# A change to a kernel

A Trainium2 kernel in raw Bass. Each change is traced through the code before it is run; then its result is given, and at the end why.

## The kernel

This version passes the check below. Parts that the changes do not touch are left out, as marked.

~~~python
import concourse.bass as bass
from concourse import mybir
from contextlib import ExitStack
FP32 = mybir.dt.float32
BF16 = mybir.dt.bfloat16
I32 = mybir.dt.int32
ALU = mybir.AluOpType
ACT = mybir.ActivationFunctionType
AX = mybir.AxisListType.X
class Chain:
    def __init__(self, engine, sem):
        self.engine, self.sem, self.base, self.k, self.closed = engine, sem, 0, 0, True
    def turn(self, i, per):
        if self.closed:
            self.start, self.closed = self.base, False
        self.at, self.k, self.per = i * per + self.start, 0, per
        return self
    def straight(self):
        self.start = self.at = self.base
        self.k, self.per, self.closed = 0, None, False
        return self
    def link(self, instruction):
        self.k += 1
        instruction.then_inc(self.sem, 1)
        self.engine.wait_ge(self.sem, self.at + self.k)
    def publish(self, instruction, sem, count):
        instruction.then_inc(sem, 1)
        self.engine.wait_ge(sem, count)
    def done(self, turns):
        assert self.per in (None, self.k), (self.k, self.per)
        self.base, self.closed = self.start + turns * self.k, True
def first_then_rest(engine, turns, body):
    body(0)
    with engine.Fori(1, turns) as i:
        body(i)
def gps_layer_kernel(nc, x, src, dst, gnn_w, gnn_al, gnn_ar, mix_wqkv, mix_mem, mix_wout, mix_bout,
                     mix_gout, mix_gpre, wr, br, ln_g, ln_b, w1, b1, w2, b2, out):
    P = 128
    N, D = x.shape
    E = src.shape[0]
    NT = (N + P - 1) // P
    LAST = N - (NT - 1) * P
    HEADS, HD = gnn_al.shape[1], gnn_al.shape[2]
    HP = HD + 1
    KC = D // P
    EP = 125
    EC = E // EP
# ... lines 48 to 54 stand in the diff
    assert TURNS <= P
    NSLOT = NG * G
    COLBITS = 13
    assert NT * P <= 1 << COLBITS
    PADCOL = NT * P - 1
    PADREC = (P << COLBITS) + PADCOL
    TW = HEADS * HP + 6
    SK = 10
    STURNS = EC // SK
    assert SK * STURNS == EC
    MH, MD, MM = mix_mem.shape[1], mix_mem.shape[2], mix_mem.shape[3]
    HID = MH * MD
    QW = 3 * HID
    NE, FH = w1.shape[0], w1.shape[2]
# ... lines 69 to 74 stand in the diff
    top = ExitStack()
    def sem(name):
        return top.enter_context(nc.semaphore(name))
    def sb(stack, name, shape, dt=FP32):
        return stack.enter_context(nc.sbuf_tensor(name, shape, dt))
    def pb(stack, name, shape, dt=FP32):
        return stack.enter_context(nc.psum_tensor(name, shape, dt))
    with top:
        X = sb(top, "X", [P, NT, D])
        ident = sb(top, "ident", [P, P])
        identb = sb(top, "identb", [P, P], BF16)
        iota_row = sb(top, "iota_row", [P, P])
        iota_i = sb(top, "iota_i", [P, 1], I32)
        iota_p = sb(top, "iota_p", [P, 1])
        ones = sb(top, "ones", [P, P])
        hl = sb(top, "hl", [P, NT, HEADS])
        start_row = sb(top, "start_row", [P, NT])
        block_of = sb(top, "block_of", [1, NG], I32)
        acc = sb(top, "acc", [P, NT, HEADS * HP])
# ... lines 94 to 96 left out
def binning_and_nodes(nc, v):
    P, N, D, E, NT, LAST, HEADS, HD, HP, KC = (v[k] for k in ("P", "N", "D", "E", "NT", "LAST", "HEADS", "HD", "HP", "KC"))
    EP, EC, G, NG, NSLOT, COLBITS, PADREC, SK, STURNS, TW = (v[k] for k in ("EP", "EC", "G", "NG", "NSLOT", "COLBITS", "PADREC", "SK", "STURNS", "TW"))
    MH, MD, MM, HID, QW, BIG, LN_EPS = (v[k] for k in ("MH", "MD", "MM", "HID", "QW", "BIG", "LN_EPS"))
    X, ident, identb, iota_row, iota_i, iota_p, ones, hl, start_row, block_of, acc = (v[k] for k in ("X", "ident", "identb", "iota_row", "iota_i", "iota_p", "ones", "hl", "start_row", "block_of", "acc"))
    sem, sb, pb, slots, table = v["sem"], v["sb"], v["pb"], v["slots"], v["table"]
    x = v["x"]
    LG = G.bit_length() - 1
    PAIR = MM
    with ExitStack() as s:
# ... lines 107 to 113 left out
        bin_f, mask, scan, rank = (edge_list(n) for n in range(3, 7))
        part = edge_list(0)
        counts = sb(s, "counts", [EP, NT])
        before = sb(s, "before", [EP, NT])
# ... lines 118 to 124 left out
        giota = sb(s, "giota", [NT, NG])
        reached = giota
        padrec = sb(s, "padrec", [P, NSLOT // P], I32)
        block_f = sb(s, "block_f", [1, NG])
        sl, sc, sd, spe, sdv, sfill = (sem(n) for n in ("edges_loaded", "constants_made", "list_chain", "counts_summed", "counts_ready", "slots_filled"))
        x_loaded = sem("x_loaded")
        with ExitStack() as s2:
            ps_before = pb(s2, "ps_before", [EP, 512])
            ps_total = pb(s2, "ps_total", [P, 512])
            ps_col = pb(s2, "ps_col", [P, 512])
            ps_block = pb(s2, "ps_block", [P, 512])
# ... lines 136 to 144 left out
            def _(act):
# ... lines 146 to 149 left out
                act.dma_start(X[0:LAST, NT - 1, :], x[(NT - 1) * P:N, :]).then_inc(x_loaded, 16)
                act.wait_ge(x_loaded, 16 * ((NT - 1 + 7) // 8 + 1))
            @block.gpsimd
            def _(pool):
# ... lines 154 to 156 left out
                pool.iota(giota[:], pattern=[[1, NG]], base=0, channel_multiplier=0, allow_small_or_imprecise_dtypes=True).then_inc(sc, 1)
# ... lines 158 to 161 left out
            def _(dve):
                c = Chain(dve, sd)
# ... lines 164 to 166 left out
                c.link(dve.tensor_copy(iota_p[:], iota_i[:]))
                c.link(dve.tensor_scalar(ident[:], iota_row[:], iota_p[:], None, ALU.is_equal))
                c.link(dve.tensor_copy(identb[:], ident[:]))
                c.link(dve.tensor_scalar(tri[:], iota_row[:], iota_p[:], None, ALU.is_gt))
                c.link(dve.tensor_single_scalar(bins_i, rows_i, 7, ALU.logical_shift_right))
                c.link(dve.tensor_copy(bin_f, bins_i))
                c.link(dve.tensor_scalar(bins_i, rows_i, P - 1, COLBITS, ALU.bitwise_and, ALU.logical_shift_left))
# ... lines 174 to 215 left out
            def _(pe):
# ... lines 217 to 223 left out
                pe.matmul(ps_block[0:1, 0:NG], ones[0:NT, 0:1], reached[:], start=True, stop=True).then_inc(spe, 1)
        nodes(nc, {**v, **locals()})
def nodes(nc, v):
    P, N, D, E, NT, LAST, HEADS, HD, HP, KC = (v[k] for k in ("P", "N", "D", "E", "NT", "LAST", "HEADS", "HD", "HP", "KC"))
    EP, EC, G, NG, NSLOT, COLBITS, PADREC, SK, STURNS, TW = (v[k] for k in ("EP", "EC", "G", "NG", "NSLOT", "COLBITS", "PADREC", "SK", "STURNS", "TW"))
    MH, MD, MM, HID, QW, BIG, LN_EPS = (v[k] for k in ("MH", "MD", "MM", "HID", "QW", "BIG", "LN_EPS"))
    X, ident, identb, iota_row, iota_i, iota_p, ones, hl, acc = (v[k] for k in ("X", "ident", "identb", "iota_row", "iota_i", "iota_p", "ones", "hl", "acc"))
    sem, sb, pb, slots, table, records, qkv = (v[k] for k in ("sem", "sb", "pb", "slots", "table", "records", "qkv"))
    GW = HEADS * HD
    with ExitStack() as s:
# ... lines 234 to 296 left out
        S = {n: sem(n) for n in names}
# ... lines 298 to 300 left out
        def _(sp):
            def turn(i, u):
                if not isinstance(i, int) or i > 0:
                    sp.wait_ge(S[f"scattered{u}"], i * 16 * SK)
                j = i * 2 + u
                sp.dma_start(staged[:, u, :, :], records[:, :, bass.ds(j * SK, SK)]).then_inc(S[f"records_staged{u}"], 16)
# ... lines 307 to 314 left out
        def _(pool):
            def turn(i, u):
                pool.wait_ge(S[f"records_staged{u}"], (i + 1) * 16)
                pool.sem_inc(S["records_taken"], 1)
                for k in range(SK):
                    pool.indirect_dma_start(slots, bass.IndirectOffsetOnAxis(staged[:, u, 0, k:k + 1], 0),
                                            staged[:, u, 1, k:k + 1], None).then_inc(S[f"scattered{u}"], 16)
# ... lines 322 to 329 left out
        def _(act):
# ... lines 331 to 353 left out
            def tile(i, u):
                t = i * 2 + u
                later = not isinstance(i, int) or i > 0
# ... lines 357 to 361 left out
                act.activation(xnt[:, u, :, :], ps_t[u][:], ACT.Copy).then_inc(S["xnt_ready"], 1)
# ... lines 363 to 365 left out
                act.activation(h_raw[:, u, :], ps_g[u][:, 0:GW], ACT.Copy).then_inc(S["h_copied"], 1)
                act.activation(qkv[:, bass.ds(t, 1), 0:QW].rearrange("p a c -> p (a c)"), ps_q[u][:, 0:QW], ACT.Copy,
                               scale=rms[:, bass.ds(t, 1)]).then_inc(S["qkv_kept"], 1)
# ... lines 369 to 376 left out
            act.activation(qkv[:, :, 0:HID], qkv[:, :, 0:HID], ACT.Exp).then_inc(S["q_exp"], 1)
            act.wait_ge(S["k_shifted"], 1)
            act.activation(mem_e, mem_k, ACT.Exp, bias=kmax[:, 1:2]).then_inc(S["mem_ready"], 1)
            def ktile_exp(i, u):
# ... lines 381 to 383 left out
                act.activation(ktile[:, u, :], qkv[:, bass.ds(t, 1), HID:2 * HID].rearrange("p a c -> p (a c)"), ACT.Exp).then_inc(S["k_exp"], 1)
# ... lines 385 to 389 left out
            def mix_tile(i, u):
# ... lines 391 to 394 left out
                act.activation(qt[:, u, :], ps_t[u][:, 0, :], ACT.Copy).then_inc(S["q_t_kept"], 1)
                act.wait_ge(S["mixed"], t + 1)
                act.activation(junk, ps_g[u][:, 0:D], ACT.Square, accum_out=n2[:, bass.ds(t, 1)]).then_inc(S["act_chain"], 1)
                act.activation(qkv[:, bass.ds(t, 1), HID:HID + D].rearrange("p a c -> p (a c)"), ps_g[u][:, 0:D], ACT.Copy).then_inc(S["mix_kept"], 1)
# ... lines 399 to 414 left out
        def _(dve):
# ... lines 416 to 442 left out
            for h in range(MH):
                ins = dve.tensor_scalar(blockm[:, h * MD:(h + 1) * MD], p5.to_broadcast([P, MD]), float(h), MD ** -0.5, ALU.is_equal, ALU.mult)
# ... lines 445 to 447 left out
            def tile(i, u):
                t = i * 2 + u
                later = not isinstance(i, int) or i > 0
# ... lines 451 to 464 left out
                for n in range(2):
                    ins = dve.tensor_tensor(prod[:, n * GW:(n + 1) * GW].rearrange("p (h c) -> p h c", h=HEADS), row_tile[:, u, :, 0:HD],
# ... lines 467 to 507 left out
            c.link(dve.tensor_tensor(res3, hr3, parts[:, :, 0:4], ALU.subtract))
            c.link(dve.tensor_copy(parts[:, :, 4:8], res3))
            c.link(dve.tensor_tensor(res3, res3, parts[:, :, 4:8], ALU.subtract))
# ... lines 511 to 520 left out
            def q_tile(i, u):
                t = i * 2 + u
                if not isinstance(i, int) or i > 0:
                    dve.wait_ge(S["q_t"], t - 1)
                sums = qsum[:, bass.ds(t * MH, MH)].unsqueeze(2).broadcast_to([P, MH, MD])
# ... lines 526 to 536 left out
            with dve.Fori(0, NT) as t:
                c.turn(t, 2)
# ... lines 539 to 544 left out
        def _(pe):
            def transposes(t, u):
                pe.wait_ge(S["normed"], t + 1)
                for k in range(KC):
                    ins = pe.transpose(ps_t[u][:, k, :], xn[:, u, k * P:(k + 1) * P], ident[:])
                ins.then_inc(S["transposed"], 1)
            def products(t, u):
# ... lines 552 to 554 left out
                for k in range(KC):
                    ins = pe.matmul(ps_q[u][:, 0:QW], xnt[:, u, k, :], w_all[:, k, GW:GW + QW], start=(k == 0), stop=(k == KC - 1))
                ins.then_inc(S["projected"], 1)
            def tile(i, u):
                t = i * 2 + u
                if not isinstance(i, int) or i > 0:
# ... lines 561 to 578 left out
            def context(i, u):
                t = i * 2 + u
                pe.wait_ge(S["k_exp"], t + 1)
                pe.matmul(ps_c[:, 0:HID + 1], ktile[:, u, :], qkv[:, bass.ds(t, 1), 2 * HID:3 * HID + 1].rearrange("p a c -> p (a c)"),
                          start=False, stop=isinstance(i, int) and t == NT - 1).then_inc(S["k_used"], 1)
# ... lines 584 to 593 left out
            pe.wait_ge(S["wc_kept"], 1)
            def mix_tile(i, u):
                t = i * 2 + u
                if not isinstance(i, int) or i > 0:
                    pe.wait_ge(S["q_t_kept"], t - 1)
                    pe.wait_ge(S["mix_kept"], t - 1)
                pe.wait_ge(S["q_scaled"], t + 1)
                pe.transpose(ps_t[u][:, 0, :], qs[:, u, :], ident[:]).then_inc(S["q_t"], 1)
                pe.wait_ge(S["q_t_kept"], t + 1)
                pe.matmul(ps_g[u][:, 0:D], qt[:, u, :], wc, start=True, stop=False)
                pe.matmul(ps_g[u][:, 0:D], ones[0:1, :], bout[0:1, :], start=False, stop=True).then_inc(S["mixed"], 1)
            def mix_pair(i):
                mix_tile(i, 0)
                mix_tile(i, 1)
# ... lines 608 to 615 stand in the diff
    TILES = UN * GT
    MAIN = TURNS // 16 * 16
    with ExitStack() as s:
        rank_t = sb(s, "rank_t", [TURNS, UN * G], BF16)
        columns = sb(s, "columns", [P, TURNS, TILES], I32)
        rank_e = sb(s, "rank_e", [P, TURNS, TILES])
        maxima = sb(s, "maxima", [P, NT, HEADS])
        pick = sb(s, "pick", [3 * HEADS, HEADS, P], BF16)
        with ExitStack() as s2:
            packed = sb(s2, "packed", [TURNS, UN * G], I32)
            packed_f = sb(s2, "packed_f", [TURNS, UN * G])
            shifted = sb(s2, "shifted", [TURNS, UN * G], I32)
            flat = sb(s2, "flat", [P, TURNS, TILES], I32)
            head_no = sb(s2, "head_no", [3 * HEADS, HEADS, P])
            part_i = sb(s2, "part_i", [P, 1], I32)
            part_f = sb(s2, "part_f", [P, 1])
            ps = [pb(s2, f"ps_slots{i}", [P, 512]) for i in range(UN)]
# ... lines 633 to 635 left out
            def _(sp):
                view = slots.rearrange("(i c) o -> i (c o)", i=TURNS)
                sp.dma_start(packed[0:MAIN, :], view[0:MAIN, :]).then_inc(loaded, 16)
                sp.dma_start(packed[MAIN:TURNS, :], view[MAIN:TURNS, :]).then_inc(loaded, 16)
            @block.gpsimd
            def _(pool):
                pool.iota(head_no[:], pattern=[[1, HEADS], [0, P]], base=0, channel_multiplier=0, allow_small_or_imprecise_dtypes=True).then_inc(made, 1)
                pool.memset(maxima[:], -BIG)
                pool.memset(acc[:], 0.0).then_inc(made, 1)
            @block.vector
            def _(dve):
                c = Chain(dve, chain)
# ... lines 648 to 651 left out
                c.link(dve.tensor_scalar(pick[:], head_no[:], part_f[0:3 * HEADS, :], None, ALU.is_equal))
                dve.wait_ge(loaded, 32)
                dve.tensor_copy(packed_f[:], packed[:]).then_inc(ready, 1)
                c.link(dve.tensor_single_scalar(shifted[:], packed[:], COLBITS, ALU.logical_shift_right))
                c.link(dve.tensor_copy(rank_t[:], shifted[:]))
                for u in range(UN):
                    dve.wait_ge(turned, u + 1)
                    c.link(dve.tensor_copy(flat[:, :, u * GT:(u + 1) * GT].rearrange("p i k -> p k i"),
                                           ps[u][:, 0:GT * TURNS].rearrange("p (k i) -> p k i", k=GT)))
                c.link(dve.tensor_single_scalar(columns[:], flat[:], (1 << COLBITS) - 1, ALU.bitwise_and))
                c.link(dve.tensor_single_scalar(flat[:], flat[:], COLBITS, ALU.logical_shift_right))
                c.link(dve.tensor_copy(rank_e[:], flat[:]))
                c.done(1)
            @block.tensor
            def _(pe):
                pe.wait_ge(ready, 1)
                for u in range(UN):
                    for k in range(GT):
                        ins = pe.transpose(ps[u][:, k * TURNS:(k + 1) * TURNS], packed_f[:, (u * GT + k) * P:(u * GT + k + 1) * P],
                                           ident[0:TURNS, 0:TURNS])
                    ins.then_inc(turned, 1)
# ... lines 673 to 719 stand in the diff
                    wait(pool, f"indices_staged{u}", i * 16 + 16)
                    wait(pool, "summed", (i - 1) * UN + u + 1)
# ... lines 722 to 825 stand in the diff
                c.link(dve.reciprocal(den, den))
                c.link(dve.tensor_tensor(a4[:, :, :, 0:HD], a4[:, :, :, 0:HD], den.unsqueeze(3).broadcast_to([P, NT, HEADS, HD]), ALU.mult))
                x4 = X[:, :, :].rearrange("p t (h c) -> p t h c", h=HEADS)
                c.link(dve.tensor_tensor(x4, x4, a4[:, :, :, 0:HD], ALU.add))
# ... lines 830 to 837 stand in the diff
                    g = i * UN + u
                    wait(pe, f"gathered{u}", i * 16 * GT + 16 * GT)
                    wait(pe, "logits_t_kept", g)
# ... lines 841 to 879 stand in the diff
    sem, sb, pb = v["sem"], v["sb"], v["pb"]
    w1, w2, wr, br, b1, b2, ln_g, ln_b, out = (v[k] for k in ("w1", "w2", "wr", "br", "b1", "b2", "ln_g", "ln_b", "out"))
    SG = 256
    ST = SG // P
    EG = (2 * NT * P + NE * (SG - 1)) // SG
    EG += EG % 2
    in_slots = nc.dram_tensor("in_slots", [EG * SG, D], FP32).ap()
    out_slots = nc.dram_tensor("out_slots", [EG * SG, D], FP32).ap()
    with ExitStack() as s:
        mean1, rstd1, mean2, rstd2 = (sb(s, n, [P, NT]) for n in ("mean1", "rstd1", "mean2", "rstd2"))
        slot_of = sb(s, "slot_of", [P, NT, 2])
        weight = sb(s, "weight", [P, NT, 2])
        expert_of = sb(s, "expert_of", [1, EG], I32)
# ... lines 893 to 895 left out
        with ExitStack() as s2:
# ... lines 897 to 915 left out
            ps_u = [pb(s2, f"ps_u{i}", [P, 512]) for i in range(2)]
            ps_l = [pb(s2, f"ps_l{i}", [P, 512]) for i in range(2)]
            ps_w = pb(s2, "ps_w", [P, 512])
            ps_s = pb(s2, "ps_s", [P, 512])
# ... lines 920 to 925 left out
            def _(sp):
# ... lines 927 to 934 left out
                rows = in_slots.shape[0]
                assert rows % P == 0
                n = 0
                for r in range(0, rows, FILL):
                    m = min(FILL, rows - r)
# ... lines 940 to 949 left out
            def _(act):
# ... lines 951 to 954 left out
                def tile(i, u):
                    t = i * 2 + u
                    act.wait_ge(S["u_turned"], t + 1)
                    if not isinstance(i, int) or i > 0:
                        act.wait_ge(S["logits_done"], t - 1)
                    act.activation(ut[:, u, :, :], ps_u[u][:, 0:D].rearrange("p (k c) -> p k c", k=KC), ACT.Copy).then_inc(S["ut_kept"], 1)
# ... lines 961 to 967 left out
                act.activation(prob[:], prob[:], ACT.Exp).then_inc(S["prob_made"], 1)
            @block.vector
            def _(dve):
                c = Chain(dve, S["f_chain"])
                def moments(mean, rstd, n):
                    c.link(dve.tensor_tensor(mean, stats[:, :, 1], stats[:, :, 4], ALU.add))
                    c.link(dve.tensor_tensor(rstd, stats[:, :, 1], stats[:, :, 4], ALU.subtract))
# ... lines 975 to 989 left out
                def tile(i, u):
                    t = i * 2 + u
                    later = not isinstance(i, int) or i > 0
# ... lines 993 to 1038 left out
                for e in range(NE):
                    ins = dve.tensor_tensor_scan(pos[:, :, e], rest[:, :, e], rest[:, :, e], before[:, e:e + 1], ALU.add, ALU.max)
# ... lines 1041 to 1053 left out
            def _(pe):
# ... lines 1055 to 1058 left out
                def tile(i, u):
# ... lines 1060 to 1063 left out
                    for k in range(KC):
                        ins = pe.transpose(ps_u[u][:, k * P:(k + 1) * P], u_tile[:, u, k * P:(k + 1) * P], ident[:])
                    ins.then_inc(S["u_turned"], 1)
# ... lines 1067 to 1078 left out
        with ExitStack() as s2:
# ... lines 1080 to 1085 left out
            def _(dve):
                def tile(i, u):
# ... lines 1088 to 1091 left out
                    dve.tensor_scalar(u_tile[:, u, :], X[:, tt, :].rearrange("p a c -> p (a c)"), mean1[:, tt], rstd1[:, tt],
                                      ALU.subtract, ALU.mult).then_inc(S["d_normed"], 1)
# ... lines 1094 to 1097 left out
                    dve.tensor_scalar(v_tile[:, u, :], u_tile[:, u, :], mean2[:, tt], rstd2[:, tt], ALU.subtract, ALU.mult).then_inc(S["d_ready"], 1)
# ... lines 1099 to 1117 left out
        with ExitStack() as s2:
# ... lines 1119 to 1130 left out
            def turns(engine, step):
                def turn(i):
                    step(i, 0)
                    step(i, 1)
                turn(0)
                with engine.Fori(1, EG // 2 - 1) as i:
                    turn(i)
                turn(EG // 2 - 1)
            def wait(engine, name, value):
                if not isinstance(value, int) or value > 0:
                    engine.wait_ge(S[name], value)
# ... lines 1142 to 1146 left out
            def _(sp):
                def step(i, u):
                    g = i * 2 + u
                    e = sp.value_load(expert_of[0:1, bass.ds(g, 1)], min_val=0, max_val=NE - 1)
                    wait(sp, "x_turned", g - 1)
                    sp.sem_inc(S["sp_passed"], 1)
                    sp.dma_start(slot_in[:, u, :, :], in_view[:, bass.ds(g, 1), :, :].rearrange("p a j c -> p (a j) c")).then_inc(S[f"slots_in{u}"], 16)
                    wait(sp, "hidden_done", (g - 1) * FC)
                    sp.sem_inc(S["sp_passed"], 1)
                    sp.dma_start(w1_sb[:, u, :, :], w1_view[:, bass.ds(e, 1), :, :].rearrange("p a k f -> p (a k) f")).then_inc(S[f"w1_in{u}"], 16)
                    wait(sp, "out_done", g - 1)
                    sp.sem_inc(S["sp_passed"], 1)
                    sp.dma_start(w2_sb[:, u, :, :], w2_view[:, bass.ds(e, 1), :, :].rearrange("p a k c -> p (a k) c")).then_inc(S[f"w2_in{u}"], 16)
                turns(sp, step)
            @block.scalar
            def _(act):
                def step(i, u):
                    g = i * 2 + u
                    e = act.value_load(expert_of[0:1, bass.ds(g, 1)], min_val=0, max_val=NE - 1)
                    wait(act, "x_turned", g + 1)
                    wait(act, "hidden_done", (g - 1) * FC)
                    for k in range(KC):
                        ins = act.activation(xt[:, u, k, :], ps_x[u][:, k, :], ACT.Identity, bias=gains[:, 1, bass.ds(e * KC + k, 1)],
                                             scale=gains[:, 0, bass.ds(e * KC + k, 1)])
                    ins.then_inc(S["xt_made"], 1)
                    wait(act, "out_done", g - 1)
                    for f in range(FC):
                        wait(act, "hidden_done", g * FC + f + 1)
                        act.activation(hid[:, u, f, :], ps_h[f % 2][:, 0:SG], ACT.Gelu, bias=b1t[:, bass.ds(e * FC + f, 1)]).then_inc(S["gelu_done"], 1)
                turns(act, step)
            @block.vector
            def _(dve):
                def step(i, u):
                    g = i * 2 + u
                    wait(dve, f"slots_out{u}", i * 16)
                    wait(dve, "out_done", g + 1)
                    dve.tensor_scalar(slot_out[:, u, :, :], ps_y[u][:], 1.0, None, ALU.mult).then_inc(S["out_kept"], 1)
                turns(dve, step)
            @block.gpsimd
            def _(pool):
                def step(i, u):
                    g = i * 2 + u
                    wait(pool, "out_kept", g + 1)
                    pool.dma_start(out_view[:, bass.ds(g, 1), :, :].rearrange("p a j c -> p (a j) c"), slot_out[:, u, :, :]).then_inc(S[f"slots_out{u}"], 16)
# ... lines 1191 to 1194 left out
            def _(pe):
                def turn_slots(i, u):
                    wait(pe, f"slots_in{u}", i * 16 + 16)
                    wait(pe, "xt_made", i * 2 + u - 1)
                    for k in range(KC):
                        for j in range(ST):
                            ins = pe.transpose(ps_x[u][:, k, j * P:(j + 1) * P], slot_in[:, u, j, k * P:(k + 1) * P], ident[:])
                    ins.then_inc(S["x_turned"], 1)
                turn_slots(0, 0)
                def step(i, u):
                    g = i * 2 + u
                    e = pe.value_load(expert_of[0:1, bass.ds(g, 1)], min_val=0, max_val=NE - 1)
                    wait(pe, f"w1_in{u}", i * 16 + 16)
                    wait(pe, "xt_made", g + 1)
                    for f in range(FC):
                        wait(pe, "gelu_done", g * FC + f - 1)
                        for k in range(KC):
                            ins = pe.matmul(ps_h[f % 2][:, 0:SG], w1_sb[:, u, k, f * P:(f + 1) * P], xt[:, u, k, :], start=(k == 0), stop=(k == KC - 1))
                        ins.then_inc(S["hidden_done"], 1)
                    if not isinstance(g, int) or g + 1 < EG:
                        turn_slots(i + (u + 1) // 2, (u + 1) % 2)
                    wait(pe, f"w2_in{u}", i * 16 + 16)
                    wait(pe, "out_kept", g - 1)
                    wait(pe, "gelu_done", g * FC + FC)
                    for j in range(ST):
                        for f in range(FC):
                            pe.matmul(ps_y[u][:, j, :], hid[:, u, f, j * P:(j + 1) * P], w2_sb[:, u, f, :], start=(f == 0), stop=False)
                        ins = pe.matmul(ps_y[u][:, j, :], ones[0:1, :], b2row[0:1, bass.ds(e * D, D)], start=False, stop=True)
                    ins.then_inc(S["out_done"], 1)
                turns(pe, step)
        with ExitStack() as s2:
            CB = 4
# ... lines 1227 to 1231 left out
            TURNS = NT // CB
            def wait(engine, name, value):
                if not isinstance(value, int) or value > 0:
                    engine.wait_ge(S[name], value)
            def turns(engine, step):
                def turn(i):
                    for u in range(CB):
                        step(i, u)
                first_then_rest(engine, TURNS, turn)
                for u in range(NT - TURNS * CB):
                    step(TURNS, u)
            @block.scalar
            def _(act):
                def step(i, u):
                    wait(act, f"c_in{u}", i * 32)
                    act.activation(slot_tile[:, u, :], slot_of[:, bass.ds(i * CB + u, 1), :].rearrange("p a c -> p (a c)"), ACT.Copy).then_inc(S[f"c_staged{u}"], 1)
# ... lines 1248 to 1250 left out
                def step(i, u):
                    wait(pool, f"c_staged{u}", i + 1)
                    wait(pool, "combined", (i - 1) * CB + u + 1)
                    pool.sem_inc(S["c_taken"], 1)
                    for n in range(2):
                        pool.indirect_dma_start(y[:, u, n, :], None, out_slots, bass.IndirectOffsetOnAxis(slot_tile[:, u, n:n + 1], 0)).then_inc(S[f"c_in{u}"], 16)
# ... lines 1257 to 1259 left out
                def step(i, u):
                    t = i * CB + u
                    xt_ = X[:, bass.ds(t, 1), :].rearrange("p a c -> p (a c)")
                    wait(dve, f"c_in{u}", i * 32 + 32)
                    dve.scalar_tensor_tensor(xt_, y[:, u, 0, :], weight[:, bass.ds(t, 1), 0], xt_, ALU.mult, ALU.add).then_inc(S["c_chain"], 1)
                    dve.wait_ge(S["c_chain"], t + 1)
                    dve.scalar_tensor_tensor(xt_, y[:, u, 1, :], weight[:, bass.ds(t, 1), 1], xt_, ALU.mult, ALU.add).then_inc(S["combined"], 1)
                turns(dve, step)
            @block.sync
            def _(sp):
# ... lines 1270 to 1276 left out
                sp.dma_start(out[(NT - 1) * P:N, :], X[0:LAST, NT - 1, :]).then_inc(S["stored"], 16)
# ... lines 1278 to 1299 left out
~~~

## The check

Each version is built for the chip and then run in the instruction-level simulator with its race detector on. The run must end, and the outputs must be finite and agree with the reference within bounds. A version can fail by a data race, a semaphore race, a deadlock, NaN or inf, wrong values, a read of memory that it has not written, or a refusal by the build. The simulator fills memory that was never written with NaN and refuses most reads of bytes that still belong to an earlier tile.

## Change 1, to the kernel above

~~~diff
--- before.py
+++ after.py
@@ -48,7 +48,7 @@
     assert EP * EC == E
     GT = 4
     G = GT * P
-    UN = 4
+    UN = 6
     NG = (E + NT * (G - 1)) // G
     TURNS = (NG + UN - 1) // UN
     NG = TURNS * UN
@@ -69,6 +69,7 @@
     FC = FH // P
     FT = 4
     BIG = 1e30
+    FAR = 2.0 ** 100
     LN_EPS = 1e-5
     slots = nc.dram_tensor("slots", [NSLOT, 1], I32).ap()
     table = nc.dram_tensor("table", [NT * P, TW], FP32).ap()
@@ -608,8 +609,8 @@
             first_then_rest(pe, NT // 2, mix_pair)
             mix_tile(NT // 2, 0)
 def attention(nc, v):
-    P, N, D, NT, HEADS, HD, HP, G, GT, NG, UN, TURNS, COLBITS, TW, BIG = (v[k] for k in (
-        "P", "N", "D", "NT", "HEADS", "HD", "HP", "G", "GT", "NG", "UN", "TURNS", "COLBITS", "TW", "BIG"))
+    P, N, D, NT, HEADS, HD, HP, G, GT, NG, UN, TURNS, COLBITS, TW, BIG, FAR = (v[k] for k in (
+        "P", "N", "D", "NT", "HEADS", "HD", "HP", "G", "GT", "NG", "UN", "TURNS", "COLBITS", "TW", "BIG", "FAR"))
     X, ident, identb, iota_row, iota_i, iota_p, ones, hl, block_of, acc = (v[k] for k in (
         "X", "ident", "identb", "iota_row", "iota_i", "iota_p", "ones", "hl", "block_of", "acc"))
     sem, sb, pb, slots, table = v["sem"], v["sb"], v["pb"], v["slots"], v["table"]
@@ -673,47 +674,54 @@
         with ExitStack() as s2:
             indices = sb(s2, "indices", [P, UN, GT], I32)
             rows = sb(s2, "rows", [P, UN, GT, TW])
+            far = sb(s2, "far", [P, 2, G], BF16)
             in_row_t = sb(s2, "in_row_t", [P, 2, G])
-            not_row = sb(s2, "not_row", [P, 2, G], BF16)
             in_row = sb(s2, "in_row", [P, 2, GT, P])
             logits_t = sb(s2, "logits_t", [3 * HEADS, 2, G], BF16)
+            masked = sb(s2, "masked", [P, HEADS, G], BF16)
             largest = sb(s2, "largest", [P, HEADS])
             bound = sb(s2, "bound", [P, HEADS])
             row_side = sb(s2, "row_side", [P, 2, 2 * HEADS])
-            delta = sb(s2, "delta", [P, 2, HEADS])
-            scale = sb(s2, "scale", [P, 2, HEADS])
+            delta = sb(s2, "delta", [P, 3, HEADS])
+            scale = sb(s2, "scale", [P, 3, HEADS])
             logit = sb(s2, "logit", [P, GT, HEADS])
-            ps_max = pb(s2, "ps_max", [P, HEADS, G])
+            far_off = sb(s2, "far_off", [P, 1])
+            ps_pick = pb(s2, "ps_pick", [P, HEADS, G])
             ps_rank = pb(s2, "ps_rank", [P, G])
-            ps_edge = pb(s2, "ps_edge", [P, 512])
-            ps_sum = pb(s2, "ps_sum", [P, 512])
-            ps_lt = pb(s2, "ps_lt", [3 * HEADS, 2 * G], BF16)
+            ps_sum = pb(s2, "ps_sum", [P, 2, 512])
+            ps_shared = pb(s2, "ps_shared", [P, 512])
+            ps_lt = ps_shared[0:3 * HEADS, 0:G // 2].bitcast(BF16)
+            ps_edge = ps_shared[:, G // 2:G // 2 + GT * 2 * HEADS]
             names = ([f"indices_staged{u}" for u in range(UN)] + [f"gathered{u}" for u in range(UN)] +
-                     ["indices_taken", "staging_passed", "rank_broadcast", "in_row_t_made", "not_row_made", "in_row_made", "logits_turned", "logits_t_kept",
-                      "masked", "largest_found", "attention_chain", "row_side_made", "delta_made", "scale_made", "edge_side_done",
-                      "logit_made", "exp_made", "messages_made", "summed", "acc_scaled", "acc_added"])
+                     ["indices_taken", "staging_passed", "far_off_made", "rank_broadcast", "far_made", "in_row_t_made", "in_row_made",
+                      "logits_turned", "logits_t_kept", "picked", "largest_found", "edge_chain", "row_chain", "row_side_made", "delta_made",
+                      "scale_made", "edge_side_done", "logit_made", "exp_made", "messages_made", "summed", "acc_scaled", "acc_added"])
             S = {n: sem(n) for n in names}
             block = s2.enter_context(nc.Block())
             def wait(engine, name, value):
                 if not isinstance(value, int) or value > 0:
                     engine.wait_ge(S[name], value)
-            def turns(engine, step):
+            def turns(engine, step, ahead):
                 def turn(i):
                     for u in range(UN):
                         step(i, u)
+                for u in range(-ahead, 0):
+                    step(0, u)
                 turn(0)
                 with engine.Fori(1, TURNS - 1) as i:
                     turn(i)
                 turn(TURNS - 1)
             def exists(g):
-                return not isinstance(g, int) or g < NG
+                return not isinstance(g, int) or 0 <= g < NG
+            def later(i, u, n):
+                return i + (u + n) // UN, (u + n) % UN
             @block.sync
             def _(sp):
                 def step(i, u):
                     wait(sp, f"gathered{u}", i * 16 * GT)
                     sp.sem_inc(S["staging_passed"], 1)
                     sp.dma_start(indices[:, u, :], columns[:, bass.ds(i, 1), u * GT:(u + 1) * GT].rearrange("p a k -> p (a k)")).then_inc(S[f"indices_staged{u}"], 16)
-                turns(sp, step)
+                turns(sp, step, 0)
             @block.gpsimd
             def _(pool):
                 def step(i, u):
@@ -722,104 +730,115 @@
                     pool.sem_inc(S["indices_taken"], 1)
                     for k in range(GT):
                         pool.indirect_dma_start(rows[:, u, k, :], None, table, bass.IndirectOffsetOnAxis(indices[:, u, k:k + 1], 0)).then_inc(S[f"gathered{u}"], 16)
-                turns(pool, step)
+                turns(pool, step, 0)
             @block.scalar
             def _(act):
-                def turn_logits(g, u):
+                def keep_logits(g, u):
                     wait(act, "logits_turned", g + 1)
-                    wait(act, "masked", g - 1)
-                    act.activation(logits_t[:, u % 2, :], ps_lt[:, 0:G], ACT.Copy).then_inc(S["logits_t_kept"], 1)
-                def mask(g, u):
-                    wait(act, "in_row_t_made", g + 1)
-                    wait(act, "masked", g - 1)
-                    act.activation(not_row[:, u % 2, :], in_row_t[:, u % 2, :], ACT.Copy, bias=-BIG, scale=BIG).then_inc(S["not_row_made"], 1)
-                turn_logits(0, 0)
-                mask(0, 0)
-                turn_logits(1, 1)
+                    wait(act, "picked", (g - 1) * HEADS)
+                    act.activation(logits_t[:, u % 2, :], ps_lt, ACT.Copy).then_inc(S["logits_t_kept"], 1)
+                def row_masks(g, u):
+                    wait(act, "rank_broadcast", g + 1)
+                    wait(act, "largest_found", (g - 1) * HEADS)
+                    act.activation(far[:, u % 2, :], ps_rank[:], ACT.Abs, bias=far_off[:], scale=FAR).then_inc(S["far_made"], 1)
+                    wait(act, "far_made", g + 1)
+                    wait(act, "edge_side_done", g - 1)
+                    act.activation(in_row_t[:, u % 2, :], far[:, u % 2, :], ACT.Relu, bias=1.0, scale=-1.0).then_inc(S["in_row_t_made"], 1)
+                act.wait_ge(S["far_off_made"], 1)
                 def step(i, u):
                     g = i * UN + u
-                    wait(act, "delta_made", g + 1)
-                    wait(act, "acc_scaled", g - 1)
-                    act.activation(scale[:, u % 2, :], delta[:, u % 2, :], ACT.Exp).then_inc(S["scale_made"], 1)
+                    if exists(g):
+                        wait(act, "logit_made", g + 1)
+                        heads = rows[:, u, :, 0:HEADS * HP].rearrange("p k (h c) -> p k h c", h=HEADS)
+                        act.activation(heads[:, :, :, HD], logit[:], ACT.Exp).then_inc(S["exp_made"], 1)
                     if exists(g + 1):
-                        mask(g + 1, u + 1)
-                    wait(act, "logit_made", g + 1)
-                    heads = rows[:, u, :, 0:HEADS * HP].rearrange("p k (h c) -> p k h c", h=HEADS)
-                    act.activation(heads[:, :, :, HD], logit[:], ACT.Exp).then_inc(S["exp_made"], 1)
+                        wait(act, "delta_made", g + 2)
+                        wait(act, "acc_scaled", g - 1)
+                        act.activation(scale[:, (u + 1) % 3, :], delta[:, (u + 1) % 3, :], ACT.Exp).then_inc(S["scale_made"], 1)
                     if exists(g + 2):
-                        turn_logits(g + 2, u)
-                turns(act, step)
+                        row_masks(g + 2, u + 2)
+                    if exists(g + 3):
+                        keep_logits(g + 3, u + 3)
+                turns(act, step, 3)
             @block.vector
             def _(dve):
-                def row_mask(i, u):
-                    g = i * UN + u
-                    wait(dve, "rank_broadcast", g + 1)
+                c = Chain(dve, S["edge_chain"])
+                r = Chain(dve, S["row_chain"])
+                dve.tensor_scalar(far_off[:], iota_p[:], -FAR, None, ALU.mult).then_inc(S["far_off_made"], 1)
+                def maximum(g, u, b):
+                    for h in range(HEADS):
+                        wait(dve, "picked", g * HEADS + h + 1)
+                        if h == 0:
+                            wait(dve, "far_made", g + 1)
+                        dve.tensor_tensor_reduce(masked[:, h, :], ps_pick[:, h, :], far[:, u % 2, :], 1.0, -BIG, ALU.subtract, ALU.max,
+                                                 largest[:, h:h + 1]).then_inc(S["largest_found"], 1)
+                def new_row_side(g, u, b):
+                    r.turn(g, 3)
+                    left = hl[:, bass.ds(b, 1), :].rearrange("p a h -> p (a h)")
+                    so_far = maxima[:, bass.ds(b, 1), :].rearrange("p a h -> p (a h)")
+                    new = row_side[:, u % 2, HEADS:2 * HEADS]
                     wait(dve, "edge_side_done", g - 1)
-                    wait(dve, "not_row_made", g - 1)
-                    dve.tensor_scalar(in_row_t[:, u % 2, :], ps_rank[:], iota_p[:], None, ALU.is_equal).then_inc(S["in_row_t_made"], 1)
+                    dve.tensor_scalar(row_side[:, u % 2, 0:HEADS], left, 1.0, None, ALU.mult)
+                    wait(dve, "largest_found", (g + 1) * HEADS)
+                    r.link(dve.tensor_tensor(bound[:], largest[:], left, ALU.add))
+                    r.link(dve.scalar_tensor_tensor(bound[:], bound[:], 0.2, bound[:], ALU.mult, ALU.max))
+                    dve.tensor_tensor(new, bound[:], so_far, ALU.max).then_inc(S["row_side_made"], 1)
+                    wait(dve, "row_side_made", g + 1)
+                    wait(dve, "scale_made", g - 2)
+                    dve.tensor_tensor(delta[:, u % 3, :], so_far, new, ALU.subtract).then_inc(S["delta_made"], 1)
+                    wait(dve, "delta_made", g + 1)
+                    r.link(dve.tensor_scalar(so_far, new, 1.0, None, ALU.mult))
+                def edge_logits(g, u):
+                    c.turn(g, 2)
+                    heads = rows[:, u, :, 0:HEADS * HP].rearrange("p k (h c) -> p k h c", h=HEADS)
+                    edge = ps_edge.rearrange("p (k c) -> p k c", k=GT)
+                    wait(dve, "edge_side_done", g + 1)
+                    wait(dve, "exp_made", g)
+                    c.link(dve.tensor_tensor(logit[:], heads[:, :, :, HD], edge[:, :, 0:HEADS], ALU.add))
+                    c.link(dve.scalar_tensor_tensor(logit[:], logit[:], 0.2, logit[:], ALU.mult, ALU.max))
+                    dve.tensor_tensor(logit[:], logit[:], edge[:, :, HEADS:2 * HEADS], ALU.subtract).then_inc(S["logit_made"], 1)
                 def edge_mask(i, u):
-                    g = i * UN + u
-                    wait(dve, "summed", g - 1)
+                    wait(dve, "summed", i * UN + u - 1)
                     rank = rank_e[:, bass.ds(i, 1), u * GT:(u + 1) * GT].rearrange("p a k -> p (a k)").unsqueeze(2).broadcast_to([P, GT, P])
                     dve.tensor_tensor(in_row[:, u % 2, :, :], iota_row[:].unsqueeze(1).broadcast_to([P, GT, P]), rank, ALU.is_equal).then_inc(S["in_row_made"], 1)
+                def messages(g, u):
+                    heads = rows[:, u, :, 0:HEADS * HP].rearrange("p k (h c) -> p k h c", h=HEADS)
+                    wait(dve, "exp_made", g + 1)
+                    dve.tensor_tensor(heads[:, :, :, 0:HD], heads[:, :, :, 0:HD],
+                                      heads[:, :, :, HD:HP].broadcast_to([P, GT, HEADS, HD]), ALU.mult).then_inc(S["messages_made"], 1)
                 def accumulate(g, u, b):
                     a = acc[:, bass.ds(b, 1), :].rearrange("p a c -> p (a c)")
                     a4 = acc[:, bass.ds(b, 1), :].rearrange("p a (h c) -> p (a h) c", h=HEADS)
                     wait(dve, "scale_made", g + 1)
                     wait(dve, "acc_added", g)
-                    dve.tensor_tensor(a4, a4, scale[:, u % 2, :].unsqueeze(2).broadcast_to([P, HEADS, HP]), ALU.mult).then_inc(S["acc_scaled"], 1)
+                    dve.tensor_tensor(a4, a4, scale[:, u % 3, :].unsqueeze(2).broadcast_to([P, HEADS, HP]), ALU.mult).then_inc(S["acc_scaled"], 1)
                     wait(dve, "acc_scaled", g + 1)
                     wait(dve, "summed", g + 1)
-                    dve.tensor_tensor(a, a, ps_sum[:, 0:HEADS * HP], ALU.add).then_inc(S["acc_added"], 1)
-                c = Chain(dve, S["attention_chain"])
-                row_mask(0, 0)
-                edge_mask(0, 0)
-                blocks = {}
+                    dve.tensor_tensor(a, a, ps_sum[:, u % 2, 0:HEADS * HP], ALU.add).then_inc(S["acc_added"], 1)
+                def block_number(g):
+                    return dve.value_load(block_of[0:1, bass.ds(g, 1)], min_val=0, max_val=NT - 1)
+                blocks = {0: block_number(0)}
                 def step(i, u):
                     g = i * UN + u
                     if u == 0:
-                        for n in range(UN):
-                            blocks[n] = dve.value_load(block_of[0:1, bass.ds(g + n, 1)], min_val=0, max_val=NT - 1)
-                        if not isinstance(g, int) or g > 0:
-                            blocks[-1] = dve.value_load(block_of[0:1, bass.ds(g - 1, 1)], min_val=0, max_val=NT - 1)
-                    b = blocks[u]
-                    c.turn(g, 5)
-                    left = hl[:, bass.ds(b, 1), :].rearrange("p a h -> p (a h)")
-                    so_far = maxima[:, bass.ds(b, 1), :].rearrange("p a h -> p (a h)")
-                    new = row_side[:, u % 2, HEADS:2 * HEADS]
-                    wait(dve, "masked", g + 1)
-                    dve.tensor_reduce(largest[:], ps_max[:], AX, ALU.max).then_inc(S["largest_found"], 1)
-                    dve.tensor_scalar(row_side[:, u % 2, 0:HEADS], left, 1.0, None, ALU.mult)
-                    wait(dve, "largest_found", g + 1)
-                    c.link(dve.tensor_tensor(bound[:], largest[:], left, ALU.add))
-                    c.link(dve.scalar_tensor_tensor(bound[:], bound[:], 0.2, bound[:], ALU.mult, ALU.max))
-                    dve.tensor_tensor(new, bound[:], so_far, ALU.max).then_inc(S["row_side_made"], 1)
-                    wait(dve, "row_side_made", g + 1)
-                    wait(dve, "scale_made", g - 1)
-                    dve.tensor_tensor(delta[:, u % 2, :], so_far, new, ALU.subtract).then_inc(S["delta_made"], 1)
-                    wait(dve, "delta_made", g + 1)
-                    c.link(dve.tensor_scalar(so_far, new, 1.0, None, ALU.mult))
-                    if not isinstance(g, int) or g > 0:
-                        accumulate(g - 1, u + 1, blocks[u - 1])
+                        for n in range(-1, UN + 1):
+                            if exists(g + n):
+                                blocks[n] = block_number(g + n)
                     if exists(g + 1):
-                        row_mask(i + (u + 1) // UN, (u + 1) % UN)
-                    heads = rows[:, u, :, 0:HEADS * HP].rearrange("p k (h c) -> p k h c", h=HEADS)
-                    edge = ps_edge[:, 0:GT * 2 * HEADS].rearrange("p (k c) -> p k c", k=GT)
-                    wait(dve, "edge_side_done", g + 1)
-                    c.link(dve.tensor_tensor(logit[:], heads[:, :, :, HD], edge[:, :, 0:HEADS], ALU.add))
-                    c.link(dve.scalar_tensor_tensor(logit[:], logit[:], 0.2, logit[:], ALU.mult, ALU.max))
-                    dve.tensor_tensor(logit[:], logit[:], edge[:, :, HEADS:2 * HEADS], ALU.subtract).then_inc(S["logit_made"], 1)
+                        maximum(g + 1, u + 1, blocks[u + 1])
+                    if exists(g):
+                        edge_logits(g, u)
                     if exists(g + 1):
-                        edge_mask(i + (u + 1) // UN, (u + 1) % UN)
-                    wait(dve, "exp_made", g + 1)
-                    dve.tensor_tensor(heads[:, :, :, 0:HD], heads[:, :, :, 0:HD],
-                                      heads[:, :, :, HD:HP].broadcast_to([P, GT, HEADS, HD]), ALU.mult).then_inc(S["messages_made"], 1)
-                    if u == UN - 1:
-                        blocks[-1] = b
-                turns(dve, step)
+                        new_row_side(g + 1, u + 1, blocks[u + 1])
+                    if exists(g):
+                        edge_mask(i, u)
+                        messages(g, u)
+                    if exists(g - 1):
+                        accumulate(g - 1, u - 1, blocks[u - 1])
+                turns(dve, step, 1)
                 accumulate(NG - 1, UN - 1, blocks[UN - 1])
                 wait(dve, "acc_added", NG)
-                c.turn(NG, 5)
+                c.turn(NG, 2)
                 den = maxima[:]
                 a4 = acc[:, :, :].rearrange("p t (h c) -> p t h c", h=HEADS)
                 c.link(dve.tensor_scalar(den, a4[:, :, :, HD], 1e-16, None, ALU.add))
@@ -830,8 +849,7 @@
             @block.tensor
             def _(pe):
                 def broadcast_rank(i, u):
-                    g = i * UN + u
-                    wait(pe, "in_row_t_made", g)
+                    wait(pe, "far_made", i * UN + u)
                     pe.matmul(ps_rank[:], identb[0:TURNS, bass.ds(i, 1)].broadcast_to([TURNS, P]), rank_t[:, u * G:(u + 1) * G],
                               start=True, stop=True).then_inc(S["rank_broadcast"], 1)
                 def turn_logits(i, u):
@@ -841,39 +859,38 @@
                     for k in range(GT):
                         ins = pe.transpose(ps_lt[:, k * P:(k + 1) * P], rows[:, u, k, HEADS * HP:TW].bitcast(BF16), identb[:])
                     ins.then_inc(S["logits_turned"], 1)
-                def mask_logits(g, u):
+                def pick_logits(g, u):
                     wait(pe, "logits_t_kept", g + 1)
-                    wait(pe, "not_row_made", g + 1)
-                    wait(pe, "largest_found", g)
                     for h in range(HEADS):
-                        pe.matmul(ps_max[:, h, :], pick[:, h, :], logits_t[:, u % 2, :], start=True, stop=False)
-                        ins = pe.matmul(ps_max[:, h, :], identb[:], not_row[:, u % 2, :], start=False, stop=True)
-                    ins.then_inc(S["masked"], 1)
-                broadcast_rank(0, 0)
-                turn_logits(0, 0)
-                mask_logits(0, 0)
-                broadcast_rank(0, 1)
-                turn_logits(0, 1)
-                def step(i, u):
-                    g = i * UN + u
+                        wait(pe, "largest_found", (g - 1) * HEADS + h + 1)
+                        pe.matmul(ps_pick[:, h, :], pick[:, h, :], logits_t[:, u % 2, :], start=True, stop=True).then_inc(S["picked"], 1)
+                def row_to_edge(g, u):
                     wait(pe, "row_side_made", g + 1)
+                    wait(pe, "in_row_t_made", g + 1)
                     wait(pe, "logit_made", g)
                     for k in range(GT):
                         ins = pe.matmul(ps_edge[:, k * 2 * HEADS:(k + 1) * 2 * HEADS], in_row_t[:, u % 2, k * P:(k + 1) * P], row_side[:, u % 2, :],
                                         start=True, stop=True)
                     ins.then_inc(S["edge_side_done"], 1)
-                    if exists(g + 1):
-                        mask_logits(g + 1, u + 1)
+                def sum_rows(g, u):
                     wait(pe, "messages_made", g + 1)
-                    wait(pe, "acc_added", g)
+                    wait(pe, "acc_added", g - 1)
                     for k in range(GT):
-                        ins = pe.matmul(ps_sum[:, 0:HEADS * HP], in_row[:, u % 2, k, :], rows[:, u, k, 0:HEADS * HP],
+                        ins = pe.matmul(ps_sum[:, u % 2, 0:HEADS * HP], in_row[:, u % 2, k, :], rows[:, u, k, 0:HEADS * HP],
                                         start=(k == 0), stop=(k == GT - 1))
                     ins.then_inc(S["summed"], 1)
+                def step(i, u):
+                    g = i * UN + u
                     if exists(g + 2):
-                        broadcast_rank(i + (u + 2) // UN, (u + 2) % UN)
-                        turn_logits(i + (u + 2) // UN, (u + 2) % UN)
-                turns(pe, step)
+                        pick_logits(g + 2, u + 2)
+                        broadcast_rank(*later(i, u, 2))
+                    if exists(g + 3):
+                        turn_logits(*later(i, u, 3))
+                    if exists(g + 1):
+                        row_to_edge(g + 1, u + 1)
+                    if exists(g):
+                        sum_rows(g, u)
+                turns(pe, step, 3)
 def experts(nc, v):
     P, N, D, NT, LAST, KC, NE, FH, FC, LN_EPS = (v[k] for k in ("P", "N", "D", "NT", "LAST", "KC", "NE", "FH", "FC", "LN_EPS"))
     X, ident, identb, iota_row, iota_i, iota_p, ones = (v[k] for k in ("X", "ident", "identb", "iota_row", "iota_i", "iota_p", "ones"))
~~~

### Trace

1. Hunks in order.
- `UN` 4 to 6: changes `TURNS`, `NG`, `NSLOT`, `TILES` (24), `MAIN`, the `ps_slots` count, `packed*`, `indices`, `rows`.
- Adds `FAR = 2.0 ** 100` and passes it to `attention`.
- Buffers: adds `far`, `masked`, `far_off`; drops `not_row`; `delta`, `scale` get 3 slots. PSUM: `ps_pick`, `ps_rank`, `ps_sum` of two banks, `ps_shared` holding `ps_lt` and `ps_edge`. New semaphores; `turns` gains `ahead`; `exists` rejects negatives.
- Pool: `ahead` 0.
- ScalarE: `keep_logits`, `row_masks` (Abs, Relu), `ahead` 3.
- VectorE: `maximum` with `tensor_tensor_reduce`, two chains, reordered step, `ahead` 1.
- TensorE: `broadcast_rank` waits `far_made`; `pick_logits`, `row_to_edge`, `sum_rows`, `ahead` 3.

2. PSUM space. The passing code held `ps_max` [P, HEADS, 512] fp32 plus four one-bank tensors. `parts[:, :, 0:4]` and `4:8` point to HEADS = 4, giving 8 banks. New: `ps_pick` 4, `ps_rank` 1, `ps_sum` 2, `ps_shared` 1, total 8. The earlier scope holds 6 `ps_slots` banks. Both fit.

3. Sizes under UN = 6. N and E are not printed. NG is a multiple of 6, `NSLOT // P` = 4·NG is whole, `TURNS` shrinks, so `TURNS <= P` and `GT * TURNS <= 512` hold. `ps_block[0:1, 0:NG]` needs NG <= 512; NG moves by at most 5. `packed[MAIN:TURNS]` is empty if TURNS is a multiple of 16, and `packed[0:MAIN]` if below 16; this cannot be computed. SBUF totals cannot be formed. With 6 even and divisible by 3, `u % 2` equals g % 2 and `u % 3` equals g % 3 on every turn.

4. Layout of `ps_shared`. `ps_lt` is partitions 0..11, fp32 columns 0..255, bytes 0..1023. `ps_edge` is partitions 0..127, columns 256..287, bytes 1024..1151. The bytes are disjoint, but both lie in one 2 KiB bank, and both cover quadrant 0. The Trainium skill, "PSUM — Partial Sum Buffer", states that two different engines on one bank × quadrant collide even at disjoint columns, reads against reads included, and that guarding must go by bank. Four users exist: TensorE writes `ps_lt` and `ps_edge`, ScalarE reads `ps_lt`, VectorE reads `ps_edge`. In the passing code these were separate banks.

5. Is ScalarE's read of `ps_lt` ordered against TensorE's write of `ps_edge`? TensorE step g runs `turn_logits` for g+3, whose last transpose raises `logits_turned` to g+4, then `row_to_edge(g + 1)`, which waits `row_side_made` >= g+2, `in_row_t_made` >= g+2, `logit_made` >= g+1. ScalarE's `keep_logits(g + 3)` waits `logits_turned` >= g+4 and `picked` >= (g+2)·4, then copies `ps_lt`.
- Prologue, g = -1: TensorE transposes group 2, `logits_turned` = 3. `row_to_edge(0)` waits `row_side_made` >= 1, `in_row_t_made` >= 1, and skips `logit_made` 0.
- `in_row_t_made` = 1 comes from `row_masks(0)` in ScalarE step -2, ahead of `keep_logits(1)` and `keep_logits(2)`.
- `row_side_made` = 1 comes from `new_row_side(0)`, behind `largest_found` = 4, `picked` = 4 (needs `logits_t_kept` = 1) and `far_made` = 1. It carries nothing of `keep_logits(2)`.
- Conversely, ScalarE step -1 waits `delta_made` >= 1, then in `row_masks(1)` waits `rank_broadcast` >= 2, `largest_found` 0 and `edge_side_done` 0 (both skipped), then `logits_turned` >= 3 and `picked` >= 4. None depends on `edge_side_done` = 1.
So `act.activation(logits_t[:, u % 2, :], ps_lt, ACT.Copy)` for group 2 and the matmuls into `ps_edge` for group 0 are unordered in both directions on one bank, quadrant 0. Both are released shortly after `row_side_made` reaches 1.

6. Middle trip, g = 8. TensorE `row_to_edge(9)` waits 10, 10 and `logit_made` 9. ScalarE step 8 ends with `keep_logits(11)`; its `row_masks(10)` waits `edge_side_done` >= 9, which is group 8, not group 9 (value 10). The gap recurs on each step until g+3 reaches NG.

7. VectorE's read of `ps_edge` against the others. `edge_logits(0)` waits `edge_side_done` >= 1 and reads `ps_edge`. TensorE step 0 runs `pick_logits(2)` (needs `logits_t_kept` 3, `largest_found` 5..8 from `maximum(1)`, which precedes `edge_logits(0)`), then `turn_logits(0, 3)`, waiting only `gathered3` and `logits_t_kept` >= 3. `logit_made` >= 1 is waited later, in `row_to_edge(1)`. TensorE therefore writes `ps_lt` while VectorE may read `ps_edge`: a second same-bank pair, both freed by the end of `maximum(1)`.

8. Deadlock in the prologue? TensorE step -3: `turn_logits(0, 0)`; ScalarE `keep_logits(0)` follows. Step -2: `pick_logits(0)` needs `logits_t_kept` 1, its `largest_found` waits -3..0 are skipped; `broadcast_rank(0, 0)`; `turn_logits(0, 1)` needs `logits_t_kept` 1. ScalarE makes `far(0)`, `keep_logits(1)`. Step -1: `pick_logits(1)` needs `largest_found` 1..4 from `maximum(0)`, available. Step 0: `exp(0)` needs `logit_made` 1, met after `row_to_edge(0)`. Pool gathers group g+3 after `summed` >= g-2, two steps old. The last steps drop the absent groups, and `accumulate(NG - 1, ...)` meets `scale_made` = NG. Progress holds.

9. Chains. `r.turn(g, 3)` has three links and `c.turn(g, 2)` two; the tail starts at 2·NG, matching. `r.link` on the `so_far` write orders the next group's read of `maxima`.

10. Byte-level buffers. `far` slot reuse waits `largest_found` >= (g-1)·4, the finish of `maximum(g - 2)`; its Relu reader for g-2 is covered through `acc_scaled` and the edge waits only indirectly. `scale` slot (g+1) % 3 waits `acc_scaled` >= g-1, group g-2, same slot. `delta` waits `scale_made` >= g-2, group g-3. `ps_sum` waits `acc_added` >= g-1. `sum_rows` has no `in_row_made` wait in the printed lines; `edge_mask` precedes `messages` on VectorE, whose queue the same skill page calls strict FIFO. `ps_rank` is now read by ScalarE only, guarded by `far_made`. `far_off` is written before `far_off_made`.

11. Values and operands. `far` = |2^100·(rank − p)|, exact, at most 2^107, finite in bf16; Relu gives 1 or 0. Unmatched entries become −1.27e30 or lower, under the −1e30 seed, so empty rows give −BIG as before. `tensor_tensor_reduce` takes one PSUM tensor input, which is legal; the Trainium skill does not say what signature that builder accepts, so a refusal stays possible. Each `ps_edge` matmul has `start=True, stop=True`, so cleared written-bits in the shared bank change no data.

12. Weighing. No hang, no space fault and no value fault appears in the printed lines. A build refusal of the new reduce call or an empty DMA would come earlier but is not shown. The shared bank gives unordered pairs of different engines on every step, first `keep_logits(2)` against `row_to_edge(0)`, then `turn_logits(0, 3)` against `edge_logits(0)`. The forecast is a PSUM bank conflict reported as a data race; a pass would need the detector to judge by bytes alone.

Verdict before the run: it fails with a data race (chance of passing: 22 in 100).

### Result

The version failed with a data race.

~~~text
PsumBankConflict: PSUM bank conflict (core 0): Activation READ(ps_shared) and the earlier PE WRITE(ps_shared) both use PSUM bank 7, partitions 0-31, and nothing orders them: the earlier instruction is PE instruction #552 and engine Activation is only synchronized with PE instructions through #548.
Prior Instruction I-3424 :  PE Matmult out=[dt.float32@ps_shared_set+280:[[512, 128], [1, 8]]] in=[dt.float32@row_side_set:[[16, 128], [1, 8]], dt.float32@in_row_t_set+384:[[1024, 128], [1, 128]]] start_tensor_calc=True stop_tensor_calc=True tile_size=(128, 128) tile_position=(0, 0)  update:S[edge_side_done]++1
Current Instruction I-1704 : ACT Activation wait:S[picked]>=4 out=[dt.bfloat16@logits_t_set:[[1024, 12], [1, 512]]] in=[dt.bfloat16@ps_shared_set:[[1024, 12], [1, 512]], 0, 1, 0] func=ActivationFunctionType.Copy  update:S[logits_t_kept]++1
~~~

## Trying a fix

Step 5 found it: `picked`>=4 marks `keep_logits` of group 2, and `ps_shared_set+280` is the k=3 matmul of `row_to_edge`, 256 + 24, sharing bank 7. Step 7's `ps_edge` read needs the reverse wait. Waits in both directions keep the shared bank and two `ps_sum` banks.

~~~diff
--- before.py
+++ after.py
@@ -857,4 +857,5 @@
                     wait(pe, f"gathered{u}", i * 16 * GT + 16 * GT)
                     wait(pe, "logits_t_kept", g)
+                    wait(pe, "logit_made", g - 2)
                     for k in range(GT):
                         ins = pe.transpose(ps_lt[:, k * P:(k + 1) * P], rows[:, u, k, HEADS * HP:TW].bitcast(BF16), identb[:])
@@ -868,4 +869,6 @@
                     wait(pe, "row_side_made", g + 1)
                     wait(pe, "in_row_t_made", g + 1)
+                    if exists(g + 2):
+                        wait(pe, "logits_t_kept", g + 3)
                     wait(pe, "logit_made", g)
                     for k in range(GT):
~~~

TensorE now alternates: the `ps_lt` copy finishes before `ps_edge` is written, and the VectorE read finishes before the next transposes; both readers are thereby ordered too. Each awaited copy or read needs only TensorE work issued earlier, and `exists(g + 2)` stops the count at NG, so no deadlock is expected. Remaining risks are a hidden second race or wrong values from the new reduction. Chance of passing: 84 in 100.

The patched version passed the check.

The run confirms that the two waits together satisfy the detector and give right values; it tested neither wait alone, and the patched version was not run on a chip. The patch cures the fault by real ordering. It gives up the overlap of `ps_edge` matmuls with ScalarE's copy, and of transposes with VectorE's read. A single `ps_sum` bank would free a bank for `ps_edge`, but would give up that part of the change.

## Why change 1 failed

The rule, from the Trainium skill, "PSUM — Partial Sum Buffer", is that two different engines that access one bank × quadrant at the same time collide even at disjoint columns, reads against reads included. In the earlier kernel `ps_lt` and `ps_edge` were tensors with a bank each, so these accesses needed no order between them.

By that page a chip can raise `PSUM_COLLISION` and return wrong read data when the accesses overlap (not run).

The trace in hindsight. Step 5 decided it and named the reported pair; step 7's pair is closed by the added `logit_made` wait.

Step 8, "two steps old": `summed` = g-2 comes from `sum_rows` of group g-3, three steps back.

Step 10, "covered through `acc_scaled`": that wait is skipped for g <= 3; `logit_made` >= g-1, waited before the Exp of group g-2, covers the Relu reader there too.

Step 4, "guarding must go by bank", is stricter than the rule: order is needed per bank × quadrant, and by bank is its simple form.

Step 12, "on every step": the last three steps, g = NG - 3 to NG - 1, have neither pair, because group g+3 does not exist.

Step 2 inferred HEADS = 4; the message confirms it (12 partitions, 8 columns). Step 3 rested on unprinted N and E. The runs settle the doubts of steps 3, 11 and 12: the build accepted the DMAs, the space and `tensor_tensor_reduce`, and the detector does not judge by bytes alone: its message names the bank and partitions 0-31.

To carry over. When two PSUM tensors are merged into one bank, list every engine that touches either slice and check that each pair of different engines on a shared quadrant is ordered by a semaphore, prologue steps with skipped waits included; disjoint columns do not protect them.
